# A change to a kernel

A Trainium2 kernel in raw Bass. Each change is traced through the code before it is run; then its result is given, and at the end why.

## The inputs

From the reference program:

~~~python
kernel_name = 'mk_sandwich_d1_jaxref_r8_6d38cf'
~~~

The reference program's inputs, by name, type and shape:

~~~text
L0_attn_x: float32 [4, 1024, 256]
L0_attn_wq: float32 [256, 2048]
L0_attn_wk: float32 [256, 512]
L0_attn_wv: float32 [256, 64]
L0_attn_wo: float32 [256, 256]
L0_ffn_w_up_q: int32 [1024, 256]
L0_ffn_w_up_scale: float32 [1024, 4]
L0_ffn_b_up: float32 [1024]
L0_ffn_w_up_lora_a: float32 [256, 16]
L0_ffn_w_up_lora_b: float32 [16, 1024]
L0_ffn_w_down_q: int32 [256, 1024]
L0_ffn_w_down_scale: float32 [256, 16]
L0_ffn_b_down: float32 [256]
L0_ffn_w_down_lora_a: float32 [1024, 16]
L0_ffn_w_down_lora_b: float32 [16, 256]
~~~

## The kernel

This version passes the check below. Parts that the changes do not touch are left out, as marked.

~~~python
from contextlib import ExitStack
import numpy as np
import concourse.bass as bass
from concourse import mybir
F32 = mybir.dt.float32
F32R = mybir.dt.float32r
F16 = mybir.dt.float16
BF16 = mybir.dt.bfloat16
I32 = mybir.dt.int32
ALU = mybir.AluOpType
ACT = mybir.ActivationFunctionType
AX_X = mybir.AxisListType.X
P = 128
B, S, D = 4, 1024, 256
NH, NG, DQK, DV = 16, 4, 128, 16
REP = NH // NG
WIN, FRONT = 64, 32
HID, RANK = 1024, 16
QBLK = 64
THETA = 10000.0
EPS = 1e-5
CH = 512
NC = B * S // CH
HALVES = S // CH
KC = D // P
HC = HID // P
BLK = CH // WIN
KEYS = 2 * WIN + FRONT
SLOTS = NG * BLK // 2
VP = 3 * (DV + 1)
PSCALE = 2.0 ** 14
MASKED = -1e30
ROPES = NG * (REP + 1)
PER_CHUNK = {"rope": ROPES, "vt": 1, "vw": 1, "vf": 1, "ot": 2, "wo": 2, "xa": 2, "up": 8,
             "down": 4, "xn": 2, "wt": 3, "wu": 4, "wd": 4}
def rope(*tile):
    return ("rope", tile)
NOW, NEXT, LAST, SETUP = 0, 1, -1, "setup"
JOBS = {
# ... lines 40 to 56 left out
ROPE_ORDER = [job[1] for wanted in (NEXT, NOW) for n in range(SLOTS) for label, job in JOBS[n]
              if label == wanted and job[0] == "rope"]
ROPE_AT = {tile: n for n, tile in enumerate(ROPE_ORDER)}
JOBS = {n: [(label, (kind, ROPE_AT[k] if kind == "rope" else k)) for label, (kind, k) in jobs]
        for n, jobs in JOBS.items()}
ON_POOL = [ROPE_AT[tile] for tile in [("q", 2, h) for h in range(REP)] + [("q", 3, 0), ("q", 3, 1)]]
SETUP_JOBS = {4: [("wt", 0), ("wt", 1), ("wt", 2)], 6: [("wu", 0)], 7: [("wu", 1)], 8: [("wu", 2)],
              9: [("wu", 3)], 11: [("wd", 0)], 12: [("wd", 1)], 13: [("wd", 2)], 14: [("wd", 3)]}
PROLOGUE = [job for n in range(SLOTS) for job in JOBS[n] if job[0] == NEXT]
EPILOGUE = [(LAST, (kind, n)) for kind, n in [("ot", 0), ("wo", 0), ("ot", 1), ("wo", 1), ("xa", 0)]
            + [("up", n) for n in range(4)] + [("xa", 1), ("down", 0), ("down", 1)]
            + [("up", n) for n in range(4, 8)] + [("down", 2), ("down", 3)]]
BANKS = 4
LN = 3
FIRST, MIDDLE, FINAL = "first", "middle", "final"
def jobs_of(body, slot):
    found = [j for j in JOBS[slot] if not (body == FIRST and j[0] == LAST)
             and not (body == FINAL and j[0] == NEXT)]
    if body == FIRST:
        found = [(SETUP, j) for j in SETUP_JOBS.get(slot, [])] + found
    return found
def plan_banks(jobs, before):
    n, plan = len(jobs), []
    held = dict(enumerate(before))
    for i, job in enumerate(jobs):
        bank = (i - n) % BANKS
        plan.append((job, bank, held.get(bank)))
        held[bank] = job
    return plan, [held[b] for b in range(BANKS)]
def older(jobs):
    return [(label if label == SETUP else label - 1, job) for label, job in jobs]
def build(nc, x, wq, wk, wv, wo, up_q, up_scale, b_up, up_a, up_b, down_q, down_scale, b_down,
          down_a, down_b, tables, mask01, mask2, ident32, ident16, out):
    ctx = ExitStack()
    with ctx:
        def sb(name, shape, dt=F32):
            return ctx.enter_context(nc.sbuf_tensor(name, shape, dt))
        def sem(name):
            return ctx.enter_context(nc.semaphore(name))
# ... lines 96 to 100 left out
        wdn_hl = [sb(f"wdn_{p}", [P, HC, D], F32R) for p in "hl"]
# ... lines 102 to 110 left out
        xa = sb("xa", [P, 4, D])
# ... lines 112 to 131 left out
        x2_hl = [sb(f"x2_{p}", [P, HC, CH // 2], F32R) for p in "hl"]
        scratch = sb("scratch", [P, 4608])
        zn = scratch[:, 0:1024].rearrange("p (t d) -> p t d", t=4)
        x1 = scratch[:, 1024:2048].rearrange("p (t d) -> p t d", t=4)
        yo = scratch[:, 2048:3072].rearrange("p (t d) -> p t d", t=4)
        x2f = scratch[:, 3072:4096].rearrange("p (b n) -> p b n", b=2)
# ... lines 138 to 156 left out
        ring = [ctx.enter_context(nc.psum_tensor(f"ring{b}", [P, CH], F32)) for b in range(BANKS)]
        ps_s = ctx.enter_context(nc.psum_tensor("ps_s", [P, 2, 512], F32))
        ps_t = ctx.enter_context(nc.psum_tensor("ps_t", [P, 1024], F32))
# ... lines 160 to 183 left out
        shift_done = [sem(f"ln{i}_shift") for i in range(4)]
# ... lines 185 to 187 left out
        x1n_done = sem("x1_normalised")
        x2h_done = sem("hidden_high_done")
        x2l_done = sem("hidden_low_done")
# ... lines 191 to 206 left out
        WSEQ = ["wk", "wq0", "wv", "wq1", "wq2", "wq3", "wo"]
# ... lines 208 to 211 left out
        def count(c, label, kind, n):
            if label == SETUP:
                return n + 1
            per = PER_CHUNK[kind]
            return c * per + (label * per + n + 1)
        def half_of(c, label):
            return (c + label) % HALVES
        def sets(c, n):
            return c * SLOTS + (n + 1)
        def over_chunks(e, body_of):
            body_of(0, FIRST)
            with e.Fori(1, NC - 1) as c:
                body_of(c, MIDDLE)
            body_of(NC - 1, FINAL)
        def planned(body):
            jobs = [j for n in range(SLOTS) for j in jobs_of(body, n)]
            plan, tail = plan_banks(jobs, older(PROLOGUE[-BANKS:]))
            by_slot, at = [], 0
            for n in range(SLOTS):
                k = len(jobs_of(body, n))
                by_slot.append(plan[at:at + k])
                at += k
            return by_slot, tail
# ... lines 235 to 237 left out
        def values_after(n, jobs):
            if n == 1:
                return 1
            work = sum({"ot": 1, "xa": 1, "xn": 1, "down": 6}.get(plan[0][1][0], 3) for plan in jobs[:-1])
            return len(jobs) - 1 if work >= 6 else len(jobs)
        def held(e, q, value):
            e.wait_ge(q, value)
            e.sem_inc(gates[e.engine], 1)
        block = ctx.enter_context(nc.Block())
        @block.sync
        def _(sp):
            def load_x(c, waited):
                if waited:
                    sp.wait_ge(done["xn"], count(c, NOW, "xn", 1))
                    sp.dma_start(xa[:, :, :], x_v[bass.ds(c + 1, 1)].rearrange("a p t d -> p (a t) d")).then_inc(ld_x, 16)
                else:
                    sp.dma_start(xa[:, :, :], x_v[0]).then_inc(ld_x, 16)
            def load_tables(c, label):
                src = tables[bass.ds(half_of(c, label), 1)] if not isinstance(c, int) else \
                    tables[half_of(c, label):half_of(c, label) + 1]
                sp.dma_start(cs[:, :, :], src.rearrange("a p t n -> p (a t) n")).then_inc(ld_cs, 16)
            def load_masks(c, label):
                src = mask01[bass.ds(half_of(c, label), 1)] if not isinstance(c, int) else \
                    mask01[half_of(c, label):half_of(c, label) + 1]
                sp.dma_start(m01[:, :, :], src.rearrange("a p t n -> p (a t) n")).then_inc(ld_m, 16)
            def load_wq(g):
                if g >= 2:
                    sp.wait_ge(w_lo, WSEQ.index(f"wq{g - 2}") + 1)
                sp.dma_start(wq_st[:, g % 2, :, :],
                             wq.rearrange("(k p) n -> p k n", p=P)[:, :, g * 512:(g + 1) * 512]
                             ).then_inc(ld_w[f"wq{g}"], 16)
            def store(c, f):
                sp.wait_ge(x1_free, c * 2 + (f - 2 + 2))
                at = out_v[bass.ds(c - 1, 1), f].rearrange("a p t d -> p (a t) d")
                sp.dma_start(at, yo[:, 2 * f:2 * f + 2, :]).then_inc(stored[f], 16)
            def setup_loads():
# ... lines 274 to 285 left out
                for hh in range(2):
                    sp.dma_start(wo_st[:, hh, :], wo.rearrange("(a hh d) n -> hh a d n", hh=2, d=DV)[hh]
                                 ).then_inc(ld_w["wo"], 16)
                sp.dma_start(bup[:, :], b_up.rearrange("(k p) -> p k", p=P), allow_slow_non_contiguous=True
                             ).then_inc(ld_w["small"], 16)
# ... lines 291 to 297 left out
            def setup_loads_late():
                sp.wait_ge(w_lo, len(WSEQ))
                sp.dma_start(deq.bitcast(I32).rearrange("p (k n) -> p k n", k=HC),
                             up_q.rearrange("(k p) n -> p k n", p=P)).then_inc(ld_w["upq"], 16)
                sp.wait_ge(padded, 1)
                sp.dma_start(upb_st[0:RANK, :], up_b).then_inc(ld_w["rank"], 16)
                sp.dma_start(dnb_st[0:RANK, :], down_b).then_inc(ld_w["rank"], 16)
            def setup_loads_last():
                sp.wait_ge(done["wu"], 4)
                sp.dma_start(deq.bitcast(I32).rearrange("p (k n) -> p k n", k=KC),
                             down_q.rearrange("(k p) n -> p k n", p=P)).then_inc(ld_w["downq"], 16)
# ... lines 309 to 330 left out
            over_chunks(sp, body_of)
            sp.wait_ge(x1_free, NC * 2 - 1)
            sp.dma_start(x1, x_v[NC - 1]).then_inc(ld_x1, 16)
            store(NC, 0)
            store(NC, 1)
            for q in stored:
                sp.wait_ge(q, 16 * (NC + 1))
        @block.tensor
        def _(pe):
            PASSES = ((0, 0), (0, 1), (1, 0))
            def claim(c, before):
                if before is not None:
                    label, (kind, n) = before
                    held(pe, taken[kind], count(c, label, kind, n))
            def scores(c, n, body):
# ... lines 346 to 355 left out
                for bb in range(2):
# ... lines 357 to 360 left out
                    for pr in range(2):
                        mm = pe.matmul(ps_s[:, bb, pr * KEYS:(pr + 1) * KEYS],
                                       qrot[:, g % 2, blk, 2 * pr:2 * pr + 2, :].rearrange("p r q -> p (r q)"),
                                       kwin[:, g, blk, :],
                                       start=False, stop=True, skip_group_check=True)
                mm.then_inc(s_done, 1)
            def transposes(c, m, body):
                pe.wait_ge(exp_done, sets(c, m))
                if body != FIRST or m:
                    pe.wait_ge(pl_done, sets(c, m - 1))
                for k in range(4):
                    pe.transpose(ps_t[:, k * P:(k + 1) * P], prob[:, k, 0:P], id32[:, :])
                pe.wait_ge(pf_done, sets(c, m))
                if body != FIRST or m >= 2:
                    pe.wait_ge(os_done, sets(c, m - 2))
                pe.transpose(ps_t[:, 4 * P:5 * P], pfront[:, :], id32[:, :]).then_inc(t_done, 1)
            def values(c, m, body):
                g, s = divmod(m % SLOTS, NG)
                last = body == FINAL and m == SLOTS - 1
                pe.wait_ge(pl_done, sets(c, m if last else m + 1))
                if last:
                    pe.wait_ge(os_done, sets(c, m - 1))
                if m == 0:
# ... lines 384 to 387 left out
                diag = vdiag[:, 0, g, :]
                pe.matmul(ps_v, ph[:, 4 * P:5 * P], diag, start=True, stop=False,
                          skip_group_check=True)
                pe.matmul(ps_v.rearrange("p (k n) -> p k n", n=VP)[:, :, 0:lo], pl[:, 4 * P:5 * P],
                          diag.rearrange("p (k n) -> p k n", n=VP)[:, :, 0:lo], start=False, stop=False,
                          skip_group_check=True)
                for k in range(4):
                    w = vwin[:, 2 * s + k // 2, g, :]
                    pe.matmul(ps_v[:, k * VP:(k + 1) * VP], ph[:, k * P:(k + 1) * P], w,
                              start=False, stop=False, skip_group_check=True)
                    mm = pe.matmul(ps_v[:, k * VP:k * VP + lo], pl[:, k * P:(k + 1) * P], w[:, 0:lo],
                                   start=False, stop=True, skip_group_check=True)
                mm.then_inc(pv_done, 1)
            def three_passes(to, terms, start=True):
                for i, (a, b) in enumerate(terms):
                    for j, (pa, pb) in enumerate(PASSES):
                        mm = pe.matmul(to, a[pa], b[pb], start=start and i == 0 and j == 0,
                                       stop=i == len(terms) - 1 and j == len(PASSES) - 1)
                return mm
            def job(c, plan):
                (label, (kind, n)), bank, before = plan
                claim(c, before)
                to = ring[bank]
                if kind == "rope":
                    tile = ROPE_ORDER[n]
                    if n == 0:
                        pe.wait_ge(taken["xn"], count(c, label, "xn", KC - 1))
                    if isinstance(c, int) and c + label == 0:
                        name = "wk" if tile[0] == "k" else f"wq{tile[1]}"
                        pe.wait_ge(w_lo, WSEQ.index(name) + 1)
                    if tile[0] == "k":
                        w, at = wk_hl, tile[1] * DQK
                    else:
                        w, at = wq_hl, (tile[1] * REP + tile[2]) * DQK
                    mm = three_passes(to[:, :], [([t[:, k, at:at + DQK] for t in w], [t[:, k, :] for t in xt_hl])
                                                 for k in range(KC)])
                elif kind == "xn":
                    pe.wait_ge(xn_done, c * 1 + (label + 1))
                    if isinstance(c, int) and c < 0:
                        pe.wait_ge(ld_w["ident"], 16)
                    for t in range(4):
                        mm = pe.transpose(to[:, t * P:(t + 1) * P], xa[:, t, n * P:(n + 1) * P], id32[:, :])
                elif kind == "vt":
                    if isinstance(c, int) and c < 0:
# ... lines 432 to 441 left out
                elif kind == "ot":
                    pe.wait_ge(o_done, c * NG + (label + 1) * NG + (n if isinstance(c, int) and c == NC else 0))
                    for b in range(4):
                        mm = pe.transpose(to[:, b * P:(b + 1) * P], oall[:, 4 * n + b, :], id32[:, :])
                elif kind == "wo":
                    pe.wait_ge(taken["ot"], count(c, label, "ot", n))
                    for i in range(2):
                        t = 2 * n + i
                        mm = three_passes(to[:, i * D:(i + 1) * D],
                                          [([o[:, hh, t * P:(t + 1) * P] for o in ot_hl], [w[:, hh, :] for w in wo_hl])
                                           for hh in range(2)])
                elif kind == "xa":
                    pe.wait_ge(x1n_done, c * 2 + (2 * label + n + 1))
                    for k in range(KC):
                        for i in range(2):
                            mm = pe.transpose(to[:, (2 * k + i) * P:(2 * k + i + 1) * P],
                                              zn[:, 2 * n + i, k * P:(k + 1) * P], id32[:, :])
                elif kind == "up":
                    f, h0 = n // 4, 2 * (n % 4)
                    if n % 4 == 0:
                        pe.wait_ge(taken["xa"], count(c, label, "xa", f))
                    for i in range(2):
                        at = (h0 + i) * P
                        mm = three_passes(to[:, i * 256:(i + 1) * 256],
                                          [([w[:, k, at:at + P] for w in wup_hl],
                                            [o[:, k, f * 256:(f + 1) * 256] for o in ot_hl]) for k in range(KC)])
                elif kind == "down":
                    pe.wait_ge(x2l_done, count(c, label, "up", 4 * (n // 2) + 3))
                    i = n % 2
                    mm = three_passes(to[:, 0:D], [([o[:, k, i * P:(i + 1) * P] for o in x2_hl],
                                                    [w[:, k, :] for w in wdn_hl]) for k in range(HC)])
                elif kind == "wt":
                    pe.wait_ge(ld_w["small"], 96)
                    blocks = [upa_st[:, k, :] for k in range(KC)] if n == 0 else \
                        [dna_st[:, 4 * (n - 1) + k, :] for k in range(4)]
                    for i, a in enumerate(blocks):
                        mm = pe.transpose(to[0:RANK, i * P:(i + 1) * P], a, id32[:, :])
                elif kind == "wu":
                    if n == 0:
                        pe.wait_ge(taken["wt"], 3)
                        pe.wait_ge(ld_w["rank"], 32)
                        pe.wait_ge(deq_done, 1)
                    k, hh = n // 2, n % 2
                    pe.matmul(to[:, :], upa_t[:, k * P:(k + 1) * P], upb_st[:, hh * 512:(hh + 1) * 512],
                              start=True, stop=False, skip_group_check=True)
                    for i in range(4):
                        t = deq.rearrange("p (k n) -> p k n", k=HC)[:, 4 * hh + i, k * P:(k + 1) * P]
                        mm = pe.matmul(to[:, i * P:(i + 1) * P], t, id32[:, :], start=False, stop=True,
                                       skip_group_check=True)
                elif kind == "wd":
                    if n == 0:
                        pe.wait_ge(deq_done, 2)
                    for i in range(2):
# ... lines 495 to 497 left out
                        for o in range(KC):
                            t = deq.rearrange("p (k n) -> p k n", k=KC)[:, o, h * P:(h + 1) * P]
                            mm = pe.matmul(to[:, i * D + o * P:i * D + (o + 1) * P], t, id32[:, :],
                                           start=False, stop=True, skip_group_check=True)
                mm.then_inc(done[kind], 1)
            def body_of(c, body):
                slots, _ = planned(body)
                for n in range(SLOTS):
# ... lines 506 to 514 left out
                    for plan in jobs[at:]:
                        job(c, plan)
            for plan in prologue:
                job(-1, plan)
            over_chunks(pe, body_of)
            transposes(NC - 1, SLOTS - 1, FINAL)
            for i, plan in enumerate(epilogue):
                if 1 <= i < 3:
                    values(NC - 1, SLOTS - 3 + i, FINAL)
                job(NC, plan)
        def hi_lo(kind, n, bank):
            to = ring[bank][:, :]
            if kind == "xn":
                return [t[:, n, :] for t in xt_hl], to
            if kind == "xa":
                return [t[:, :, n * 256:(n + 1) * 256] for t in ot_hl], to.rearrange("p (k n) -> p k n", k=KC)
            if kind == "ot":
                return [t[:, :, n * 256:(n + 1) * 256].rearrange("p h (b q) -> p b h q", q=WIN) for t in ot_hl], \
                    to.rearrange("p (b h q) -> p b h q", b=4, h=2)
            if kind == "wu":
                return [t[:, n // 2, (n % 2) * 512:(n % 2 + 1) * 512] for t in wup_hl], to
            return [t[:, 2 * n:2 * n + 2, :] for t in wdn_hl], to.rearrange("p (k n) -> p k n", k=2)
        def value_parts():
            return vrest.rearrange("p (w g d) -> p w g d", g=NG, d=DV), \
                [vwin[:, :, :, i * (DV + 1):i * (DV + 1) + DV] for i in range(3)]
        def rotated_queries(n):
            _, g, h = ROPE_ORDER[n]
            return [qrot[:, g % 2, :, h, :]] + [t[:, n % 2, :].rearrange("p (b n) -> p b n", n=WIN)
                                                for t in (straight, turned)]
        def weight(name):
            if name[:2] == "wv":
                return [(wv_st[:, k, :], [t[:, k, :] for t in wv_hl]) for k in range(KC)]
            if name[:2] == "wo":
                return [(wo_st[:, k, :], [t[:, k, :] for t in wo_hl]) for k in range(2)]
            if name[:2] == "wk":
                src, parts, at = wk_st, wk_hl, 0
            else:
                g = int(name[2])
                src, parts, at = wq_st[:, g % 2, :, :], wq_hl, g * 512
            return [(src[:, k, :].rearrange("p (h f t) -> p h t f", h=4, t=2),
                     [t[:, k, at:at + 512].rearrange("p (h t f) -> p h t f", h=4, t=2) for t in parts])
                    for k in range(KC)]
        @block.scalar
        def _(act):
            def exp(c, n):
                act.wait_ge(max_done, sets(c, n))
                if not (isinstance(c, int) and c == 0 and n == 0):
                    act.wait_ge(t_done, sets(c, n - 1))
                for k in range(4):
                    e = nc.scalar.activation(prob[:, k, :],
                                             ps_s[:, k // 2, (k % 2) * KEYS:(k % 2 + 1) * KEYS],
                                             ACT.Exp, bias=nmax[:, n % 2, k:k + 1])
                e.then_inc(exp_done, 1)
            def prob_high(c, m):
                act.wait_ge(t_done, sets(c, m))
                nc.scalar.activation(p_hl[0][:, m % 2, :], ps_t[:, 0:5 * P], ACT.Copy, scale=PSCALE
                                     ).then_inc(ph_done, 1)
            def split_weight(name):
                i = WSEQ.index(name)
                act.wait_ge(ld_w[name], 32 if name == "wo" else 16)
                for src, parts in weight(name):
                    e = nc.scalar.activation(parts[0], src, ACT.Copy)
                e.then_inc(w_hi, 1)
            def item(c, plan):
                (label, (kind, n)), bank, _ = plan
                ps = ring[bank]
                act.wait_ge(done[kind], count(c, label, kind, n))
                if kind == "rope":
                    if not (isinstance(c, int) and c + label == 0 and n < 2):
                        act.wait_ge(rot_done, count(c, label, kind, n - 2))
                    nc.scalar.activation(turned[0:64, n % 2, :], ps[64:128, :], ACT.Copy)
                    nc.scalar.activation(turned[64:128, n % 2, :], ps[0:64, :], ACT.Copy).then_inc(swapped, 1)
                elif kind == "vt":
                    if isinstance(c, int) and c < 0:
                        act.wait_ge(zeroed, 1)
                    else:
                        nc.scalar.activation(vt[:, 0:WIN], vt[:, CH:CH + WIN], ACT.Copy).then_inc(v_carry, 1)
                        act.wait_ge(v_carry, c + (label + 0))
                    nc.scalar.activation(vtf[:, :].rearrange("p (k n) -> p k n", k=4),
                                         ps[0:64, 0:FRONT].unsqueeze(1).broadcast_to([64, 4, FRONT]), ACT.Copy)
                    nc.scalar.activation(vt[:, WIN:], ps[0:64, :], ACT.Copy).then_inc(taken["vt"], 1)
                elif kind == "vw":
                    nc.scalar.activation(vwin[:, :, :, 0:DV], ps[:, :].rearrange("p (w g d) -> p w g d", g=NG, d=DV),
                                         ACT.Copy).then_inc(high["vw"], 1)
                elif kind == "vf":
                    nc.scalar.activation(vfp[:, 0, :], ps[:, 0:64], ACT.Copy).then_inc(high["vf"], 1)
                elif kind == "wo":
                    act.wait_ge(shift_done[1], count(c, label, "wo", n))
                    for i in range(2):
                        e = normalise(1, zn[:, 2 * n + i, :], ps[:, i * D:(i + 1) * D], 2 * n + i)
                    e.then_inc(taken["wo"], 1)
                elif kind == "up":
                    if n >= 2:
                        act.wait_ge(x2l_done, count(c, label, kind, n - 2))
                    for i in range(2):
                        h = 2 * (n % 4) + i
                        e = nc.scalar.activation(x2f[:, n % 2, i * 256:(i + 1) * 256], ps[:, i * 256:(i + 1) * 256],
                                                 ACT.Relu, bias=bup[:, h:h + 1])
                    e.then_inc(taken["up"], 1)
                elif kind == "wt":
                    act.wait_ge(padded, 1)
                    if n == 0:
                        nc.scalar.activation(upa_t[0:RANK, :], ps[0:RANK, 0:256], ACT.Copy).then_inc(taken["wt"], 1)
                    else:
                        nc.scalar.activation(dna_t[0:RANK, (n - 1) * 512:n * 512], ps[0:RANK, :], ACT.Copy
                                             ).then_inc(taken["wt"], 1)
                else:
                    parts, src = hi_lo(kind, n, bank)
                    nc.scalar.activation(parts[0], src, ACT.Copy).then_inc(high[kind], 1)
            def normalise(i, to, src, t):
                return nc.scalar.activation(to, src, ACT.Identity, bias=nmr[:, i, t:t + 1], scale=rstd[:, i, t:t + 1])
            def normalise_x1(c):
                for f in range(2):
                    act.wait_ge(shift_done[2], c * 2 + (2 * LAST + f + 1))
                    for t in (2 * f, 2 * f + 1):
                        e = normalise(2, zn[:, t, :], x1[:, t, :], t)
                    e.then_inc(x1n_done, 1)
            def normalise_y(c, label, n):
                act.wait_ge(shift_done[3], c * 2 + (2 * label + n + 1))
                for i in range(2):
                    t = 2 * n + i
                    e = normalise(3, yo[:, t, :], yo[:, t, :], t)
                e.then_inc(y_norm, 1)
            def body_of(c, body):
                slots, _ = planned(body)
                for n in range(SLOTS):
                    if body != FIRST or n:
                        prob_high(c, n - 1)
                    exp(c, n)
                    if n:
                        for (label, (kind, k)), _, _ in slots[n - 1]:
                            if kind == "down" and k % 2:
                                normalise_y(c, label, k // 2)
                    for plan in sorted(slots[n], key=lambda plan: plan[0][1] == ("wo", 1)):
                        if plan[0][1][0] != "down":
                            item(c, plan)
                    if body == FIRST and n in after_slot:
                        split_weight(after_slot[n])
                    if n == 6 and body != FIRST:
                        normalise_x1(c)
            for plan, name in zip(prologue, before_job):
                if name:
                    split_weight(name)
                item(-1, plan)
            act.wait_ge(ld_w["small"], 96)
            over_chunks(act, body_of)
            prob_high(NC - 1, SLOTS - 1)
            for plan in epilogue:
                kind, n = plan[0][1]
                if kind != "down":
                    item(NC, plan)
                    if (kind, n) == ("wo", 1):
                        normalise_x1(NC)
                elif n % 2:
                    normalise_y(NC, LAST, n // 2)
        @block.vector
        def _(dve):
            V = nc.vector
            def maxima(c, n):
                dve.wait_ge(s_done, sets(c, n))
                V.tensor_reduce(nmax[:, n % 2, :].rearrange("p (b r) -> p b r", b=2),
                                ps_s[:, :, 0:2 * KEYS].rearrange("p b (r k) -> p b r k", r=2),
                                AX_X, ALU.max, negate=True).then_inc(max_done, 1)
            def prob_low(c, m):
                dve.wait_ge(ph_done, sets(c, m))
                V.scalar_tensor_tensor(p_hl[1][:, m % 2, :], ps_t[:, 0:5 * P], PSCALE, p_hl[0][:, m % 2, :],
                                       ALU.mult, ALU.subtract).then_inc(pl_done, 1)
            def sum_parts(c, m, body):
                m = m % SLOTS if m >= 0 else m
                g, s = divmod(m % SLOTS, NG)
                dve.wait_ge(pv_done, sets(c, m))
                if s == 0 and not (body == FIRST and m == 0):
                    dve.wait_ge(o_done, c * NG + (m // NG))
                V.tensor_reduce(osum[:, s, :, :], ps_v.rearrange("p (k a n) -> p k n a", k=4, a=3),
                                AX_X, ALU.add).then_inc(os_done, 1)
            def normalise_heads(c, m, body):
                m = m % SLOTS if m >= 0 else m
                g, s = divmod(m % SLOTS, NG)
                by_halves = body == FINAL and m // NG == NG - 1
                if s < NG - 1 and not (by_halves and s == 1):
                    return
                dve.wait_ge(os_done, sets(c, m))
                s0 = NG // 2 if by_halves and s == NG - 1 else 0
                outs, blocks = slice(4 * s0, 4 * s + 4), slice(2 * s0, 2 * s + 2)
                some = osum[:, :, :, :].rearrange("p s k n -> p (s k) n")[:, outs, :]
                V.reciprocal(rsum[:, outs].unsqueeze(2), some[:, :, DV:DV + 1]).then_inc(r_done, 1)
                dve.wait_ge(r_done, c * NG + (m // NG + 1 + (s0 > 0)))
                if g == 0 and body != FIRST:
                    dve.wait_ge(done["ot"], count(c, LAST, "ot", 1))
                V.tensor_tensor(oall[:, blocks, g * 32:(g + 1) * 32].rearrange("p b (r d) -> p b r d", r=2),
                                some[:, :, 0:DV].rearrange("p (b r) d -> p b r d", r=2),
                                rsum[:, outs].rearrange("p (b r) -> p b r", r=2).unsqueeze(3).broadcast_to(
                                    [P, 2 * (s - s0 + 1), 2, DV]),
                                ALU.mult).then_inc(o_done, 1)
            def ln_stats(i, srcs, t0, before):
                q, n = ln_step[i], len(srcs)
                for t, src in enumerate(srcs):
                    e = V.bn_stats(st[:, i, t0 + t, :], src)
                e.then_inc(q, 1)
                held(dve, q, before + 1)
                for t in range(n):
                    e = V.bn_aggr(mv[:, i, t0 + t, :], st[:, i, t0 + t, :])
                e.then_inc(q, 1)
                dve.wait_ge(q, before + 2)
                V.tensor_scalar(minus_mean[:, i, t0:t0 + n].unsqueeze(2), mv[:, i, t0:t0 + n, 0:1], -1.0, None,
                                ALU.mult)
                V.tensor_scalar(vareps[:, i, t0:t0 + n].unsqueeze(2), mv[:, i, t0:t0 + n, 1:2], EPS, None,
                                ALU.add).then_inc(q, 1)
            def stats_x(c, label):
                dve.wait_ge(ld_x, c * 16 + 16 * (label + 1))
                ln_stats(0, [xa[:, t, :] for t in range(4)], 0, c * LN + LN * label)
            def normalise_x(c, label):
                dve.wait_ge(rstd_done[0], c + (label + 1))
                for t in range(4):
                    e = V.tensor_scalar(xa[:, t, :], xa[:, t, :], mv[:, 0, t, 0:1], rstd[:, 0, t:t + 1],
                                        ALU.subtract, ALU.mult)
                e.then_inc(xn_done, 1)
            def stats_x1(c, f):
                dve.wait_ge(x1_done, c * 2 + (2 * LAST + f + 1))
                ln_stats(2, [x1[:, 2 * f + i, :] for i in range(2)], 2 * f, c * (2 * LN) + (2 * LAST + f) * LN)
            def split_weight(name):
                i = WSEQ.index(name)
                dve.wait_ge(w_hi, i + 1)
                for src, parts in weight(name):
                    e = V.tensor_tensor(parts[1], src, parts[0], ALU.subtract)
                e.then_inc(w_lo, 1)
            def dequant(n):
                q, w = (up_q, down_q)[n], deq.bitcast(I32)
                dve.wait_ge(ld_w[("upq", "downq")[n]], 16)
                dve.wait_ge(ld_w["small"], 96)
                tiles, sc = ((HC, scu), (KC, scd))[n]
                wide = 2048 // tiles
                for k in range(tiles):
                    v = w[:, k * wide:(k + 1) * wide].rearrange("p (b n) -> p b n", n=QBLK)
                    o = deq[:, k * wide:(k + 1) * wide].rearrange("p (b n) -> p b n", n=QBLK)
                    e = V.scalar_tensor_tensor(o, v, -7.5, sc[:, k, :].unsqueeze(2).broadcast_to([P, wide // QBLK, QBLK]),
                                               ALU.add, ALU.mult)
                e.then_inc(deq_done, 1)
            def cosines(c, label, n, bank):
                dve.wait_ge(swapped, count(c, label, "rope", n))
                if n == 0:
                    dve.wait_ge(ld_cs, c * 16 + 16 * (label + 1))
                if not (isinstance(c, int) and c + label == 0 and n < 2):
                    dve.wait_ge(rot_done, count(c, label, "rope", n - 2))
                V.tensor_tensor(straight[:, n % 2, :], ring[bank][:, :], cs[:, 0, :], ALU.mult
                                ).then_inc(taken["rope"], 1)
# ... lines 761 to 798 left out
            def item(c, plan):
                (label, (kind, n)), bank, _ = plan
                ps = ring[bank]
                if kind == "rope":
                    cosines(c, label, n, bank)
                elif kind in ("xn", "ot", "xa", "wu", "wd"):
                    dve.wait_ge(high[kind], count(c, label, kind, n))
                    parts, src = hi_lo(kind, n, bank)
                    V.tensor_tensor(parts[1], src, parts[0], ALU.subtract).then_inc(taken[kind], 1)
                elif kind == "vw":
                    dve.wait_ge(high["vw"], count(c, label, kind, n))
                    if not (isinstance(c, int) and c == 0):
                        dve.wait_ge(v_wide, c * 2)
                    else:
                        dve.wait_ge(zeroed, 1)
                    rest, part = value_parts()
                    V.tensor_tensor(rest, ps[:, :].rearrange("p (w g d) -> p w g d", g=NG, d=DV), part[0],
                                    ALU.subtract).then_inc(taken["vw"], 1)
                elif kind == "vf":
                    dve.wait_ge(high["vf"], count(c, label, kind, n))
                    V.tensor_tensor(vfrest[:, :], ps[:, 0:64], vfp[:, 0, :], ALU.subtract).then_inc(taken["vf"], 1)
                elif kind == "wo":
                    dve.wait_ge(done["wo"], count(c, label, kind, n))
                    ln_stats(1, [ps[:, i * D:(i + 1) * D] for i in range(2)], 2 * n, count(c, label, kind, n - 1) * LN)
                elif kind == "up":
                    dve.wait_ge(taken["up"], count(c, label, kind, n))
                    V.tensor_copy(x2_hl[0][:, 2 * (n % 4):2 * (n % 4) + 2, :],
                                  x2f[:, n % 2, :].rearrange("p (k n) -> p k n", k=2)).then_inc(x2h_done, 1)
                elif kind == "down":
                    dve.wait_ge(done["down"], count(c, label, kind, n))
                    f, i = divmod(n, 2)
                    if i == 0:
                        dve.wait_ge(stored[f], c * 16 + (16 * label + 16))
                    V.tensor_tensor(yo[:, n, :], ps[:, 0:D], bdn[:, :], ALU.add).then_inc(taken["down"], 1)
                    if i == 1:
                        dve.wait_ge(taken["down"], count(c, label, kind, n))
                        ln_stats(3, [yo[:, 2 * f + i, :] for i in range(2)], 2 * f, c * (2 * LN) + (2 * label + f) * LN)
            def front_values(c):
                b = c * 5
                dve.wait_ge(taken["vf"], count(c, NOW, "vf", 0))
                V.tensor_copy(vfp[:, 1, :], vfrest[:, :]).then_inc(v_step, 1)
                dve.wait_ge(v_step, b + 1)
                V.tensor_tensor(vfp[:, 2, :], vfrest[:, :], vfp[:, 1, :], ALU.subtract).then_inc(v_step, 1)
                dve.wait_ge(v_step, b + 2)
                half = half_of(c, NOW)
                for t in range(4):
                    rows = slice(32 * t, 32 * t + 32)
                    if isinstance(c, int):
                        to = vdiag[rows, half, :, t * VP:(t + 1) * VP]
                    else:
# ... lines 849 to 853 left out
            def flush(c, keep=0):
                while len(waiting) > keep:
                    label, n = waiting.pop(0)
                    if n not in ON_POOL:
                        rotate(c, label, n)
            def items(c, plans, keep=1):
                for plan in plans:
                    label, (kind, n) = plan[0]
                    if kind == "rope":
                        flush(c, keep)
                        waiting.append((label, n))
                    item(c, plan)
# ... lines 866 to 910 left out
                e = V.memset(vdiag[32 * t:32 * t + 32, :, :, t * VP + DV:t * VP + DV + 1], 1.0)
            e.then_inc(zeroed, 1)
            stats_x(-1, NEXT)
            normalise_x(-1, NEXT)
            for plan, name in zip(prologue, before_job):
                if name:
                    split_weight(name)
                items(-1, [plan], keep=0)
            over_chunks(dve, body_of)
            normalise_heads(NC - 1, SLOTS - 3, FINAL)
            prob_low(NC - 1, SLOTS - 1)
            for i, plan in enumerate(epilogue):
                item(NC, plan)
                if i < 2:
                    sum_parts(NC - 1, SLOTS - 2 + i, FINAL)
                if i == 1:
                    normalise_heads(NC - 1, SLOTS - 1, FINAL)
                if plan[0][1] == ("wo", 1):
                    stats_x1(NC, 0)
                    stats_x1(NC, 1)
        @block.gpsimd
        def _(pool):
            G = nc.gpsimd
            def item(c, plan):
                label, (kind, n) = plan[0]
                if kind == "rope":
                    pool.wait_ge(swapped, count(c, label, "rope", n))
                    if n == 0:
                        pool.wait_ge(ld_cs, c * 16 + 16 * (label + 1))
                    G.tensor_tensor(turned[:, n % 2, :], turned[:, n % 2, :], cs[:, 1, :], ALU.mult
                                    ).then_inc(sin_done, 1)
                elif kind == "up":
                    pool.wait_ge(x2h_done, count(c, label, kind, n))
                    k = 2 * (n % 4)
                    G.tensor_tensor(x2_hl[1][:, k:k + 2, :], x2f[:, n % 2, :].rearrange("p (k n) -> p k n", k=2),
                                    x2_hl[0][:, k:k + 2, :], ALU.subtract).then_inc(x2l_done, 1)
                elif kind == "down" and n % 2:
                    power(3, n - 1, 2, c * 2 + (2 * label + n // 2))
                elif kind == "wo":
                    power(1, 2 * n, 2, count(c, label, kind, n - 1))
            def residual(c, plan):
                label, (kind, n) = plan[0]
                if n == 0:
                    pool.wait_ge(ld_x1, c * 16 + 16 * (label + 1))
                pool.wait_ge(taken["wo"], count(c, label, kind, n))
                G.tensor_tensor(x1[:, 2 * n:2 * n + 2, :], x1[:, 2 * n:2 * n + 2, :], zn[:, 2 * n:2 * n + 2, :],
                                ALU.add).then_inc(x1_done, 1)
            def power(i, t0, n, before):
                pool.wait_ge(ln_step[i], before * LN + LN)
                G.tensor_tensor(rstd[:, i, t0:t0 + n], vareps[:, i, t0:t0 + n], minus_half[:, 0:n], ALU.pow
                                ).then_inc(rstd_done[i], 1)
                pool.wait_ge(rstd_done[i], before + 1)
                G.tensor_tensor(nmr[:, i, t0:t0 + n], minus_mean[:, i, t0:t0 + n], rstd[:, i, t0:t0 + n], ALU.mult
                                ).then_inc(shift_done[i], 1)
            def power_x(c, label):
                power(0, 0, 4, c + label)
            def power_x1(c, f):
                power(2, 2 * f, 2, c * 2 + (2 * LAST + f))
            def gather_front(c, n):
                pool.wait_ge(exp_done, sets(c, n))
                if not (isinstance(c, int) and c == 0 and n == 0):
                    pool.wait_ge(t_done, sets(c, n - 1))
                pool.sem_inc(gates[pool.engine], 1)
                G.tensor_copy(pfront[:, :].rearrange("p (k n) -> p k n", k=4), prob[:, :, P:KEYS]
                              ).then_inc(pf_done, 1)
            def rotate(c, label, n):
                g = ROPE_ORDER[n][1]
                pool.wait_ge(sin_done, count(c, label, "rope", n))
                pool.wait_ge(taken["rope"], count(c, label, "rope", n))
                pool.wait_ge(rot_done, count(c, label, "rope", n - 1))
                if g >= 2 or not (isinstance(c, int) and c + label == 0):
                    pool.wait_ge(s_done, c * SLOTS + (label * SLOTS + NG * g - NG))
                G.tensor_tensor(*rotated_queries(n), ALU.add).then_inc(rot_done, 1)
            def window_values(c):
                rest, part = value_parts()
                held(pool, taken["vw"], count(c, NOW, "vw", 0))
                G.tensor_copy(part[1], rest).then_inc(v_wide, 1)
                pool.wait_ge(v_wide, c * 2 + 1)
                G.tensor_tensor(part[2], rest, part[1], ALU.subtract).then_inc(v_wide, 1)
            def finish(c, label, n):
                pool.wait_ge(y_norm, c * 2 + (2 * label + n + 1))
                G.tensor_tensor(yo[:, 2 * n:2 * n + 2, :], yo[:, 2 * n:2 * n + 2, :], x1[:, 2 * n:2 * n + 2, :],
                                ALU.add).then_inc(x1_free, 1)
            def body_of(c, body):
                slots, _ = planned(body)
                for n in range(SLOTS):
# ... lines 997 to 1003 left out
                    if body == FIRST and n == 3:
                        pool.wait_ge(w_lo, len(WSEQ))
                        pool.wait_ge(v_wide, 2)
                        G.memset(scratch[:, 2048:4608], 0.0).then_inc(padded, 1)
                    if n:
                        for (label, (kind, k)), _, _ in slots[n - 1]:
                            if kind == "down" and k % 2:
                                finish(c, label, k // 2)
                    if n == 8 and body != FINAL:
                        power_x(c, NEXT)
                    if n == 6 and body != FIRST:
                        power_x1(c, 1)
                    for plan in slots[n]:
                        item(c, plan)
                    if n == 5 and body != FIRST:
                        power_x1(c, 0)
                    for plan in slots[n]:
                        if plan[0][1][0] == "wo":
                            residual(c, plan)
            pool.wait_ge(zeroed, 1)
            power_x(-1, NEXT)
            for plan in prologue:
                item(-1, plan)
            over_chunks(pool, body_of)
            for plan in epilogue:
                item(NC, plan)
                kind, n = plan[0][1]
                if kind == "wo":
                    residual(NC, plan)
                    if n == 1:
                        power_x1(NC, 0)
                        power_x1(NC, 1)
                if kind == "down" and n % 2:
                    finish(NC, LAST, n // 2)
def constants():
    freq = (1.0 / THETA ** (np.arange(0, DQK, 2)[:DQK // 2].astype(np.float32) / DQK)).astype(np.float32)
    ang = np.outer(np.arange(S, dtype=np.float32), freq).T
    scale = np.float32(float(DQK) ** -0.25)
    cos, sin = np.cos(ang) * scale, np.sin(ang) * scale
    tables = np.stack([np.concatenate([cos, cos]), np.concatenate([-sin, sin])], 1)
    tables = tables.reshape(P, 2, HALVES, CH).transpose(2, 0, 1, 3)
    q = np.arange(P) % WIN
    half_masks = []
    for blk in range(3):
        row = WIN * blk + q[:, None]
        band_keys = WIN * (blk - 1) + np.arange(2 * WIN)[None, :]
        band = (band_keys >= 0) & (band_keys <= row) & (band_keys > row - WIN)
        front_keys = np.arange(FRONT)[None, :]
        front = front_keys <= row - WIN
        ok = np.concatenate([band, front], 1)
        half_masks.append(np.tile(np.where(ok, 0.0, MASKED), (1, 2)))
    mask01 = np.stack([np.stack([half_masks[0], half_masks[1]], 1), np.stack([half_masks[2]] * 2, 1)])
    return (np.ascontiguousarray(tables, dtype=np.float32), mask01, half_masks[2], np.eye(P))
_INS = ["L0_attn_x", "L0_attn_wq", "L0_attn_wk", "L0_attn_wv", "L0_attn_wo", "L0_ffn_w_up_q",
        "L0_ffn_w_up_scale", "L0_ffn_b_up", "L0_ffn_w_up_lora_a", "L0_ffn_w_up_lora_b", "L0_ffn_w_down_q",
        "L0_ffn_w_down_scale", "L0_ffn_b_down", "L0_ffn_w_down_lora_a", "L0_ffn_w_down_lora_b"]
def kernel(**inputs):
# ... lines 1061 to 1068 left out
    args = [nc.dram_tensor(f"in_{k}", a.shape, mybir.dt.from_np(a.dtype), kind="ExternalInput").ap()
            for k, a in arrays.items()]
    out = nc.dram_tensor("out", (B, S, D), F32, kind="ExternalOutput").ap()
# ... lines 1072 to 1075 left out
~~~

## The check

Each version is built for the chip and then run in the instruction-level simulator with its race detector on. The run must end, and the outputs must be finite and agree with the reference within bounds. A version can fail by a data race, a semaphore race, a deadlock, NaN or inf, wrong values, a read of memory that it has not written, or a refusal by the build. The simulator fills memory that was never written with NaN and refuses most reads of bytes that still belong to an earlier tile. The race detector takes semaphore waits and drains, with what follows from them, as order. Queue order serves between TensorE's matmuls and transposes, except in the row-tile case below; on another engine it does not order a compute instruction's write after an earlier compute instruction's read, whatever the distance. It also counts as data races, when nothing orders them, two engines on one PSUM bank and 32-partition quadrant, reads included; two matmuls from different row tiles of one tiling mode into one bank and quadrant; and two Pool instructions in which different Q7 cores both read or both write the same 16 partitions, the cores being counted from each operand's start partition. A wait on an engine's compute instruction covers its earlier compute instructions. Most reads of SBUF or PSUM bytes last written under another tensor's name are refused, padding included.

## Change 1, to the kernel above

~~~diff
--- before.py
+++ after.py
@@ -398,11 +398,11 @@
                     mm = pe.matmul(ps_v[:, k * VP:k * VP + lo], pl[:, k * P:(k + 1) * P], w[:, 0:lo],
                                    start=False, stop=True, skip_group_check=True)
                 mm.then_inc(pv_done, 1)
-            def three_passes(to, terms, start=True):
+            def three_passes(to, terms, first=True, last=True):
                 for i, (a, b) in enumerate(terms):
                     for j, (pa, pb) in enumerate(PASSES):
-                        mm = pe.matmul(to, a[pa], b[pb], start=start and i == 0 and j == 0,
-                                       stop=i == len(terms) - 1 and j == len(PASSES) - 1)
+                        mm = pe.matmul(to, a[pa], b[pb], start=first and i == 0 and j == 0,
+                                       stop=last and i == len(terms) - 1 and j == len(PASSES) - 1)
                 return mm
             def job(c, plan):
                 (label, (kind, n)), bank, before = plan
@@ -466,10 +466,13 @@
                                           [([w[:, k, at:at + P] for w in wup_hl],
                                             [o[:, k, f * 256:(f + 1) * 256] for o in ot_hl]) for k in range(KC)])
                 elif kind == "down":
-                    pe.wait_ge(x2l_done, count(c, label, "up", 4 * (n // 2) + 3))
-                    i = n % 2
-                    mm = three_passes(to[:, 0:D], [([o[:, k, i * P:(i + 1) * P] for o in x2_hl],
-                                                    [w[:, k, :] for w in wdn_hl]) for k in range(HC)])
+                    f, i = divmod(n, 2)
+                    for k in range(0, HC, 2):
+                        if i == 0:
+                            pe.wait_ge(x2l_done, count(c, label, "up", 4 * f + k // 2))
+                        mm = three_passes(to[:, 0:D], [([o[:, j, i * P:(i + 1) * P] for o in x2_hl],
+                                                        [w[:, j, :] for w in wdn_hl]) for j in (k, k + 1)],
+                                          first=k == 0, last=k == HC - 2)
                 elif kind == "wt":
                     pe.wait_ge(ld_w["small"], 96)
                     blocks = [upa_st[:, k, :] for k in range(KC)] if n == 0 else \
@@ -537,6 +540,9 @@
         def value_parts():
             return vrest.rearrange("p (w g d) -> p w g d", g=NG, d=DV), \
                 [vwin[:, :, :, i * (DV + 1):i * (DV + 1) + DV] for i in range(3)]
+        def hidden_parts(n):
+            k = 2 * (n % 4)
+            return [t[:, k:k + 2, :] for t in x2_hl], x2f[:, n % 2, :].rearrange("p (k n) -> p k n", k=2)
         def rotated_queries(n):
             _, g, h = ROPE_ORDER[n]
             return [qrot[:, g % 2, :, h, :]] + [t[:, n % 2, :].rearrange("p (b n) -> p b n", n=WIN)
@@ -623,12 +629,11 @@
                     nc.scalar.activation(parts[0], src, ACT.Copy).then_inc(high[kind], 1)
             def normalise(i, to, src, t):
                 return nc.scalar.activation(to, src, ACT.Identity, bias=nmr[:, i, t:t + 1], scale=rstd[:, i, t:t + 1])
-            def normalise_x1(c):
-                for f in range(2):
-                    act.wait_ge(shift_done[2], c * 2 + (2 * LAST + f + 1))
-                    for t in (2 * f, 2 * f + 1):
-                        e = normalise(2, zn[:, t, :], x1[:, t, :], t)
-                    e.then_inc(x1n_done, 1)
+            def normalise_x1(c, f):
+                act.wait_ge(shift_done[2], c * 2 + (2 * LAST + f + 1))
+                for t in (2 * f, 2 * f + 1):
+                    e = normalise(2, zn[:, t, :], x1[:, t, :], t)
+                e.then_inc(x1n_done, 1)
             def normalise_y(c, label, n):
                 act.wait_ge(shift_done[3], c * 2 + (2 * label + n + 1))
                 for i in range(2):
@@ -651,7 +656,8 @@
                     if body == FIRST and n in after_slot:
                         split_weight(after_slot[n])
                     if n == 6 and body != FIRST:
-                        normalise_x1(c)
+                        normalise_x1(c, 0)
+                        normalise_x1(c, 1)
             for plan, name in zip(prologue, before_job):
                 if name:
                     split_weight(name)
@@ -661,12 +667,14 @@
             prob_high(NC - 1, SLOTS - 1)
             for plan in epilogue:
                 kind, n = plan[0][1]
+                if (kind, n) == ("wo", 1):
+                    normalise_x1(NC, 0)
                 if kind != "down":
                     item(NC, plan)
-                    if (kind, n) == ("wo", 1):
-                        normalise_x1(NC)
-                elif n % 2:
-                    normalise_y(NC, LAST, n // 2)
+                if (kind, n) == ("xa", 0):
+                    normalise_x1(NC, 1)
+                if (kind, n) in (("up", 7), ("down", 3)):
+                    normalise_y(NC, LAST, int(kind == "down"))
         @block.vector
         def _(dve):
             V = nc.vector
@@ -729,6 +737,11 @@
                     e = V.tensor_scalar(xa[:, t, :], xa[:, t, :], mv[:, 0, t, 0:1], rstd[:, 0, t:t + 1],
                                         ALU.subtract, ALU.mult)
                 e.then_inc(xn_done, 1)
+            def hidden_low(c, label, job):
+                n = job[1]
+                dve.wait_ge(x2h_done, count(c, label, "up", n))
+                parts, src = hidden_parts(n)
+                V.tensor_tensor(parts[1], src, parts[0], ALU.subtract).then_inc(x2l_done, 1)
             def stats_x1(c, f):
                 dve.wait_ge(x1_done, c * 2 + (2 * LAST + f + 1))
                 ln_stats(2, [x1[:, 2 * f + i, :] for i in range(2)], 2 * f, c * (2 * LN) + (2 * LAST + f) * LN)
@@ -822,8 +835,8 @@
                     ln_stats(1, [ps[:, i * D:(i + 1) * D] for i in range(2)], 2 * n, count(c, label, kind, n - 1) * LN)
                 elif kind == "up":
                     dve.wait_ge(taken["up"], count(c, label, kind, n))
-                    V.tensor_copy(x2_hl[0][:, 2 * (n % 4):2 * (n % 4) + 2, :],
-                                  x2f[:, n % 2, :].rearrange("p (k n) -> p k n", k=2)).then_inc(x2h_done, 1)
+                    parts, src = hidden_parts(n)
+                    V.tensor_copy(parts[0], src).then_inc(x2h_done, 1)
                 elif kind == "down":
                     dve.wait_ge(done["down"], count(c, label, kind, n))
                     f, i = divmod(n, 2)
@@ -920,14 +933,17 @@
             normalise_heads(NC - 1, SLOTS - 3, FINAL)
             prob_low(NC - 1, SLOTS - 1)
             for i, plan in enumerate(epilogue):
+                if plan[0][1] == ("wo", 1):
+                    stats_x1(NC, 0)
                 item(NC, plan)
+                if plan[0][1][0] == "up":
+                    hidden_low(NC, *plan[0])
+                if plan[0][1] == ("xa", 0):
+                    stats_x1(NC, 1)
                 if i < 2:
                     sum_parts(NC - 1, SLOTS - 2 + i, FINAL)
                 if i == 1:
                     normalise_heads(NC - 1, SLOTS - 1, FINAL)
-                if plan[0][1] == ("wo", 1):
-                    stats_x1(NC, 0)
-                    stats_x1(NC, 1)
         @block.gpsimd
         def _(pool):
             G = nc.gpsimd
@@ -941,9 +957,8 @@
                                     ).then_inc(sin_done, 1)
                 elif kind == "up":
                     pool.wait_ge(x2h_done, count(c, label, kind, n))
-                    k = 2 * (n % 4)
-                    G.tensor_tensor(x2_hl[1][:, k:k + 2, :], x2f[:, n % 2, :].rearrange("p (k n) -> p k n", k=2),
-                                    x2_hl[0][:, k:k + 2, :], ALU.subtract).then_inc(x2l_done, 1)
+                    parts, src = hidden_parts(n)
+                    G.tensor_tensor(parts[1], src, parts[0], ALU.subtract).then_inc(x2l_done, 1)
                 elif kind == "down" and n % 2:
                     power(3, n - 1, 2, c * 2 + (2 * label + n // 2))
                 elif kind == "wo":
@@ -1026,13 +1041,12 @@
                 item(-1, plan)
             over_chunks(pool, body_of)
             for plan in epilogue:
-                item(NC, plan)
                 kind, n = plan[0][1]
+                if kind != "up":
+                    item(NC, plan)
                 if kind == "wo":
                     residual(NC, plan)
-                    if n == 1:
-                        power_x1(NC, 0)
-                        power_x1(NC, 1)
+                    power_x1(NC, n)
                 if kind == "down" and n % 2:
                     finish(NC, LAST, n // 2)
 def constants():
~~~

### Trace

**Step 1. The hunks, in order.**
- `three_passes`: keyword `start` becomes `first`/`last`, which drive the start and stop flags.
- `down` in `job` (PE): one call over HC=8 terms becomes four calls over two terms. The x2l_done wait is per pair, and only for i == 0.
- `hidden_parts(n)`: names slices of x2_hl and x2f.
- ACT: `normalise_x1(c, f)` takes one half; the loop body calls both halves. In the epilogue half 0 goes before wo1, half 1 after xa0, and normalise_y(0) moves from down1 to up7.
- DVE: new `hidden_low`, used only in the epilogue; `up` uses hidden_parts. stats_x1(NC,0) goes before wo1, stats_x1(NC,1) after xa0.
- Pool: the epilogue skips `up`; power_x1(NC,n) follows each residual.

**Step 2. Do the down groups still accumulate correctly?** For k=0, `first=k == 0` gives start at i=0, j=0. For k=2, 4 and 6 start is False, so those calls add onto bits set by the first. stop is True only for k=6, i=1, j=2. The term order is 0,1,…,7 with the same three passes, all to `to[:, 0:D]`, and no other matmul comes between the calls. The Trainium skill says the first matmul clears the bits over its bank and later ones accumulate, so one start per group is right. `mm` is the k=6 final matmul, so done["down"] rises once. Visible callers of three_passes pass no `start=`. The callers in the omitted lines of `job` are not shown and are not guessed at.

**Step 3. Is every x2 block present before it is read?** Block pair k is written by up job 4f + k//2. Down0 in the epilogue waits `count(NC, -1, "up", 0..3)` = 8NC-7, 8NC-6, 8NC-5, 8NC-4. Down2 waits 8NC-3 to 8NC. In a middle trip, c=3 with label LAST gives 17..20 for f=0 and 21..24 for f=1. Down1 and down3 have no wait, but PE passed the final one in down0 or down2, as EPILOGUE shows. The JOBS table is left out, so the order inside the loop body is not visible.

**Step 4. Can x2 be overwritten while down reads it?** Up4 rewrites x2_hl blocks 0 and 1. PE issues up4 after down1. ACT waits done["up"], DVE waits taken["up"], and then writes both parts. A wait on that PE matmul covers earlier matmuls, so down0 and down1 have read. The DVE copy of up4 also overwrites what DVE's own hidden_low(0) read. hidden_low(0) raises x2l_done, PE down0 waits on it, and up4's chain returns to DVE. That is closed by semaphores, not by queue order.

**Step 5. Is hidden_low itself ordered and legal?** `dve.wait_ge(x2h_done, count(c, label, "up", n))` puts a semaphore between the copy and the subtract, which same-engine read-after-write on VectorE requires. Both inputs are SBUF tensors starting at partition 0, so no quadrant mismatch arises. x2f slot n%2 is reused by ACT up n only after `x2l_done` reaches job n-2, which now covers DVE's copy and subtract. For n=0 and n=1 ACT has no such wait. PE's down2 of the preceding chunk waited for up7's low part before issuing up0, and done["up"] carries that to ACT.

**Step 6. x2l_done now has two incrementing engines: a semaphore race?** Pool makes all increments up to 8(NC-1); DVE starts at 8NC-7. DVE's first needs x2h_done from epilogue up0, then taken up0, then done up0. PE reached up0 after the preceding down2, which waited for 8(NC-1), provided the loop's downs precede the epilogue, which PE's order gives. Hence all Pool increments precede DVE's first. ACT's up2 wait is 8NC-7 and up3's 8NC-6, met by DVE alone. No wait has a choice of source.

**Step 7. Does the new epilogue order deadlock around wo and xa?**
- Pool wo0: power(1), then residual 0 waits taken wo0 from ACT, then power_x1(NC,0) waits ln_step[2] ≥ (2NC-2)·3+3.
- DVE: ot0, wo0, ot1, then stats_x1(NC,0), waiting x1_done ≥ 2NC-1 from residual 0. ot1 needs high ot1 from ACT and done ot1 from PE; PE's o_done comes from normalise_heads after DVE's wo0. None needs power_x1.
- ACT: wo0, ot1, normalise_x1(NC,0) on shift_done[2] ≥ 2NC-1, then wo1. Pool supplies that after DVE's stats.
- DVE wo1 gives ln_step[1]; Pool, past power_x1(NC,0), runs power(1,2); ACT does wo1; Pool residual 1.
- PE xa0 waits x1n_done ≥ 2NC-1, already raised by ACT. ACT xa0, DVE xa0, stats_x1(NC,1), Pool power_x1(NC,1), and ACT's half 1 follow. ACT's xa0 precedes its half 1, so DVE's xa0 item can finish.
- PE claims the bank of job i-4: xa0 needs ot0, up0 needs wo0, up2 needs wo1, up3 needs xa0. All come earlier on each engine.

No cycle arises.

**Step 8. Does the later half deadlock?** Pool at down1 runs power(3) then finish(0), which waits y_norm. ACT raises it after up7. Up4..up7 once needed Pool for their low parts; here `if kind != "up": item(NC, plan)` removes Pool, and DVE supplies x2l_done. PE up6 claims down0 and up7 claims down1, both taken by DVE before its up4. ACT up7 therefore arrives without Pool; y_norm reaches 2NC-1; Pool moves to down3. Down2 claims up4 and down3 claims up5, both served by ACT's taken["up"].

**Step 9. Do halves of zn, x1 and the statistics collide?** ACT's early half 0 rewrites zn[:,0:2]; residual 0 read those, and x1_done, ln_step[2] and shift_done[2] order it. wo1 writes zn[:,2:4], apart from what xa0 reads. Half 1 rewrites zn[:,2:4] after residual 1 through the same chain. stats_x1(NC,0) rewrites minus_mean[:,2,0:2] and vareps; Pool's preceding power_x1 reads are earlier than residual 0, so the x1_done wait covers them. nmr and rstd columns are rewritten after Pool waited taken["wo"], which ACT raised after the preceding chunk's normalise_x1.

**Step 10. Does delayed normalise_y collide with DVE?** It rewrites yo[:,0:2] after shift_done[3] ≥ 2NC-1, following DVE's statistics. DVE's down2 and down3 write yo[:,2] and yo[:,3]; columns 2:4 of rstd and nmr are separate. finish(0) waits y_norm, and the store waits x1_free.

**Step 11. Forecast.** No fault follows from the printed lines. The riskiest new access is DVE writing x2_hl[1] in the epilogue under a semaphore Pool used until then. PE's per-pair `pe.wait_ge(x2l_done, ...)`, followed by done["up"] and taken["up"], closes both the data order and the hand-over. The residue is unseen callers and the loop job table. The version is expected to pass.

Verdict before the run: it passes the check (chance of passing: 88 in 100).

### Result

The version passed the check.

## Why change 1 passed

A near version deadlocked:

~~~text
DeadlockException: Deadlock detected!
simulate(): machine quiescent with 13 timeline(s) still parked — deadlock:
  Core 0: PL waits for ACT, ACT waits for PL.
  The program has branches, so an instruction said to be still to come may never run.
  Core 0: PL is stuck at I-6350 (TensorTensor, kernel.py:1007): network_normalised (Sem169) is 14 and must be >= 15. ACT I-4161 (Activation, kernel.py:631) would add 1, but comes 1 instruction after I-4160, where ACT is stuck; 1 more instruction would add to it.
  Core 0: ACT is stuck at I-4160 (Activation, kernel.py:631): ln3_shift (Sem162) is 15 and must be >= 16. PL I-6354 (TensorTe
~~~

From that version to this one:

~~~diff
--- before.py
+++ after.py
@@ -675,5 +675,5 @@
                     normalise_x1(NC, 1)
                 if (kind, n) in (("up", 7), ("down", 3)):
-                    normalise_y(NC, LAST, n // 4)
+                    normalise_y(NC, LAST, int(kind == "down"))
         @block.vector
         def _(dve):
~~~

Deferring the first output normalisation past `up7` could most easily have broken here. Pool stops at `down1` in `finish`, which waits on `y_norm`, and ACT must answer with the matching half. NC is 4·1024/512 = 8. The line `normalise_y(NC, LAST, int(kind == "down"))` passes 0 at `up7`, so `shift_done[3]` must reach 2·8-2+0+1 = 15. Pool has already posted that in `power` for `down1`. ACT raises `y_norm` to 15, Pool leaves `finish(0)`, posts 16 at `down3`, and ACT runs half 1.

The near version passed `n // 4`: 7//4 = 1 at `up7` and 3//4 = 0 at `down3`, so the halves were swapped. ACT then wanted 16 while Pool wanted `y_norm` at 15. The message shows exactly this: `ln3_shift` is 15 and must be >= 16 on ACT, `network_normalised` is 14 and must be >= 15 on Pool. The sixteenth increment comes from `power` at `down3`, which stands behind Pool's own wait (likely the truncated I-6354). The deciding rule comes from the code and the message: an in-order engine stuck on a wait cannot issue the later instruction that feeds its partner.

On a chip. No chip run of this version is shown, and a pass in the simulator leaves that open.

The trace in hindsight. The forecast was right. Step 8 decided it: Pool's `finish(0)` waits `y_norm`, ACT raises it after `up7`, and up6 and up7 claim only banks that DVE frees. Step 10 gives the matching wait, 2NC-1 = 15. The trace took half 0 at `up7` (steps 1 and 10) without writing out `int(kind == "down")`, and named the x2l_done hand-over as the riskiest place, although the near version broke on the half's index. The simulator pass settles its doubts about the left-out `three_passes` callers and the loop's job order; steps 3 and 6 rested partly on that unprinted JOBS table.

To carry over. When a deferred normalisation is keyed to a different job, evaluate its half index at each trigger and compare the semaphore value it waits for with what the producer can post before its own wait on the result.
